# A change to a kernel

A Trainium2 kernel in raw Bass. Each change is traced through the code before it is run; then its result is given, and at the end why.

## The inputs

From the reference program:

~~~python
kernel_name = 'mk_seq_postln_d2_jaxref_r8_32e182'
~~~

The reference program's inputs, by name, type and shape:

~~~text
L0_attn_x: float32 [4, 1024, 128]
L0_attn_qkv_w: float32 [128, 384]
L0_attn_qkv_b: float32 [384]
L0_attn_out_w: float32 [128, 128]
L0_attn_out_b: float32 [128]
L0_attn_g_attn: float32 [128]
L0_attn_b_attn: float32 [128]
L0_attn_g1: float32 [128]
L0_attn_b1: float32 [128]
L0_attn_g2: float32 [128]
L0_attn_b2: float32 [128]
L0_attn_w_ctx: float32 [128, 128]
L0_attn_w_x: float32 [128, 128]
L0_attn_b_inl: float32 [128]
L0_attn_ff_w1: float32 [128, 512]
L0_attn_ff_b1: float32 [512]
L0_attn_ff_w2: float32 [512, 128]
L0_attn_ff_b2: float32 [128]
L0_ffn_weight: float32 [128, 128]
L0_ffn_disha: float32 [64, 128]
L1_attn_Wqkv: float32 [128, 384]
L1_attn_bqkv: float32 [384]
L1_attn_Wout: float32 [128, 128]
L1_attn_bout: float32 [128]
L1_ffn_W1: float32 [128, 512]
L1_ffn_b1: float32 [512]
L1_ffn_W2: float32 [512, 128]
L1_ffn_b2: float32 [128]
~~~

## The kernel

This version passes the check below. Parts that the changes do not touch are left out, as marked.

~~~python
import concourse.bass as bass
from concourse import mybir
from contextlib import ExitStack
F32 = mybir.dt.float32
BF16 = mybir.dt.bfloat16
ALU = mybir.AluOpType
ACT = mybir.ActivationFunctionType
AX_X = mybir.AxisListType.X
P = 128
B, SEQ, D = 4, 1024, 128
H, HD = 16, 8
FF = 512
# ... lines 13 to 15 left out
TOK = B * SEQ
TILES = TOK // P
BANK = 512
CH = 512
CT = CH // P
NCH = 4
NLOOP = TOK // (CH * NCH)
# ... lines 23 to 35 stand in the diff
               ("lin", D), ("dis", D), ("q1", D), ("k1", D), ("v1", D), ("o1", D), ("g1", FF), ("g2", FF)):
    W_AT[_n] = (_at, _w)
# ... lines 38 to 42 left out
R_AT = {n: i for i, n in enumerate(("bv0", "fb2", "bv1", "bo1", "hb2"))}
def chunk_tiles(it, c):
    return bass.ds((it * NCH + c) * CT, CT)
# ... lines 46 to 55 left out
def stage_semaphores(nc, ctx, prefix, taken):
    def sem(n):
        taken.append(ctx.enter_context(nc.semaphore(f"{prefix}_{n}")))
        return taken[-1]
    return sem
def retire(nc, taken):
    with nc.Block() as block:
        @block.sync
# ... lines 64 to 70 stand in the diff
    first_of = [min(n for n, s in enumerate(steps) if s[0] == qh) for qh in range(QH)]
    last_of = [max(n for n, s in enumerate(steps) if s[0] == qh) for qh in range(QH)]
    heads_of = [((0, 1, 2, 3),) if CH - lo <= BANK // 2 else ((0, 1), (2, 3)) for _, _, lo in steps]
    exp_before = [sum(len(x) for x in heads_of[:n]) for n in range(NS + 1)]
    NE = exp_before[NS]
    diagonal = [causal and kt * P >= qh * CH for qh, kt, _ in steps]
# ... lines 77 to 84 stand in the diff
    beside, at = [], 0
    for m in range(NG * NS):
        upto = at
# ... lines 88 to 92 left out
        at = upto
# ... lines 94 to 97 left out
    for m in range(NG * NS):
        for r, k in beside[m]:
            if k == NU - 1:
                at = m + 1
                while through[at]:
                    at += 1
                through[at].append(("max", r))
    def batch_schedule(last):
        keep = (lambda r: r < NG) if last else (lambda r: True)
# ... lines 107 to 119 stand in the diff
        negm = sb("negm", [P, GH * QT], F32)
        msp = sb("msp", [GH * QT, 3, P], BF16)
        mres = sb("mres", [GH * QT, 2, P], F32)
# ... lines 123 to 125 left out
        ps = ctx.enter_context(nc.psum_tensor(f"{name}_ps", [P, 8 * BANK], F32))
        s_ps = [ps[:, n * BANK:(n + 1) * BANK] for n in range(2)]
# ... lines 128 to 137 stand in the diff
        keyed = sem("keyed")
        exped = sem("exped")
# ... lines 140 to 148 left out
        max_split = sem("max_split")
        max_stored = sem("max_stored")
# ... lines 151 to 166 stand in the diff
                sp.dma_start(mine.rearrange("s r c -> r s c"), msp[:, :, :]).then_inc(max_stored, 16)
                sp.wait_ge(max_stored, 16 * (g + 1))
                sp.dma_start(Qs[u][MROW:MROW + 3, :, :].rearrange("p h (t c) -> p (h t) c", c=P), mine)\
                    .then_inc(max_rows[u], 16)
            def body(b, u, ahead):
# ... lines 172 to 184 stand in the diff
                    body(b, u, NG)
            for u in range(NG):
                body(B - 1, u, NG - 1 - u)
        @block.gpsimd
        def _(pool):
            def values(b, u):
                pool.tensor_copy(vs[u % 2][:, :, :, 0:HD],
                                 v_tm[:, bass.ds(b * QT, QT), u * GH * HD:(u + 1) * GH * HD]
                                 .rearrange("p t (h d) -> p t h d", d=HD)).then_inc(v_ready, 1)
            def body(b, u, more):
                g = NG * b + u
                for n, (qh, kt, lo) in enumerate(steps):
# ... lines 197 to 199 left out
                    if diagonal[n]:
                        pool.wait_ge(masked, FREE + ND * g + sum(diagonal[:n]))
                        pool.wait_ge(exped, 2 * FREE + NE * g + exp_before[n + 1])
                        pool.tensor_tensor(held[:, 0:1], held[:, 1:2], held[:, 1:2], ALU.mult)
                        blk = pT[(u * NS + n) % PRING][:, :, lo:lo + P]
# ... lines 205 to 211 stand in the diff
            pool.wait_ge(v_clear, 2)
            for i in range(2):
                pool.memset(vs[i][:, :, :, HD:HD + 1], 1.0).then_inc(v_clear, 1)
# ... lines 215 to 222 left out
        def _(act):
            def evacuate(g, qh):
                act.wait_ge(weighed, PRING + NS * g + last_of[qh] + 1)
                act.wait_ge(turned, FREE + QH * g + qh)
                act.activation(outT[:, :], pv_ps, ACT.Copy).then_inc(evacuated, 1)
            with act.Fori(0, B) as b:
                due = None
                for m in range(NG * NS):
                    g, n = NG * b + m // NS, m % NS
                    qh, kt, lo = steps[n]
                    act.wait_ge(weighed, NS * NG * b + m + 1)
                    for e, hs in enumerate(heads_of[n]):
                        k = exp_before[n] + e
                        act.wait_ge(keyed, NE * g + k + 1)
                        src = st_ps[k % 2].rearrange("p (h c) -> p h c", h=len(hs))[:, :, 0:CH - lo]
                        act.activation(pT[m % PRING][:, hs[0]:hs[-1] + 1, lo:CH], src, ACT.Exp, scale=SCALE)\
                            .then_inc(exped, 1)
                    if due:
                        evacuate(*due)
                    due = (g, qh) if n == last_of[qh] else None
                evacuate(*due)
        @block.vector
        def _(dve):
            def reduce(g, r, k):
                h, qt, part, at, w = units[k]
# ... lines 248 to 258 left out
            def split(g, turns):
                src = t_ps[0:GH * QT, 0:P]
                dve.wait_ge(max_turned, g + 1)
                if not isinstance(g, int) or g:
                    dve.wait_ge(max_stored, 16 * g)
                dve.tensor_copy(msp[:, 0, :], src).then_inc(max_part, 1)
                dve.wait_ge(max_part, 3 * g + 1)
                dve.tensor_tensor(mres[:, 0, :], src, msp[:, 0, :], ALU.subtract).then_inc(turn_read, 1)
                dve.wait_ge(turn_read, turns + 1)
                dve.tensor_copy(msp[:, 1, :], mres[:, 0, :]).then_inc(max_part, 1)
                dve.wait_ge(max_part, 3 * g + 2)
                dve.tensor_tensor(mres[:, 1, :], mres[:, 0, :], msp[:, 1, :], ALU.subtract).then_inc(max_part, 1)
                dve.wait_ge(max_part, 3 * g + 3)
                dve.tensor_copy(msp[:, 2, :], mres[:, 1, :]).then_inc(max_split, 1)
            def norm(b, u, qh):
                half = QH * (NG * b + u) + qh
                src = t_ps.rearrange("p (t h c) -> p t h c", t=CT, h=GH)
                dve.wait_ge(turned, FREE + half + 1)
                dve.reciprocal(rc[:, :, :], src[:, :, :, HD]).then_inc(recips, 1)
                dve.wait_ge(recips, half + 1)
                dst = attn_tm[:, bass.ds(b * QT + qh * CT, CT), u * GH * HD:(u + 1) * GH * HD]
# ... lines 280 to 282 left out
            def batch(b, last):
                units_at, turns_at = batch_schedule(last)
                turns = 1 + TURNS * b
                for m in range(NG * NS + 2):
# ... lines 287 to 291 left out
                        turns = turns + 1
                    for r, k in units_at[m] if m < NG * NS else ():
# ... lines 294 to 303 stand in the diff
            dve.memset(negm[:, :], 0.0).then_inc(turned, FREE)
            for started, count in ((exped, 2 * FREE), (weighed, PRING), (evacuated, FREE), (turned, FREE)):
# ... lines 306 to 316 left out
        def _(pe):
            def score(g, r, k):
                h, qt, part, at, w = units[k]
# ... lines 320 to 371 left out
            def batch(b, last):
                units_at, turns_at = batch_schedule(last)
                turns = 1 + TURNS * b
                for m in range(NG * NS + 2):
# ... lines 376 to 384 left out
                    for i, (piece, *args) in enumerate(pieces):
                        piece(*args)
                        for r, k in todo[len(todo) * i // len(pieces):len(todo) * (i + 1) // len(pieces)]:
                            if k == 0:
                                pe.wait_ge(loaded[r % NG], LOADS * (b + r // NG + 1))
                            score(NG * b + r, r, k)
# ... lines 391 to 397 stand in the diff
            pe.wait_ge(loaded[1], LOADS)
            for k in range(LEAD):
# ... lines 400 to 405 left out
class Norm:
    def __init__(self, ctx, nc, taken, name, roots):
        def sb(n, shape):
            return ctx.enter_context(nc.sbuf_tensor(f"{name}_{n}", shape, F32))
        sem = stage_semaphores(nc, ctx, name, taken)
        self.eps, self.neg_half = roots
        self.bst, self.mv = sb("bst", [P, NCH, CT, 6]), sb("mv", [P, NCH, CT, 2])
        self.ve, self.rs = sb("ve", [P, NCH, CT]), sb("rs", [P, NCH, CT])
        self.stats_in, self.mean_var, self.eps_added, self.rooted, self.done = (
            sem(n) for n in ("stats_in", "mean_var", "eps_added", "rooted", "done"))
    def on_vector(self, dve, n0, before, src, dst):
        def stats(c):
            for t in range(CT):
                last = dve.bn_stats(self.bst[:, c, t, :], src(c)[:, t, :])
            last.then_inc(self.stats_in, 1)
        def mean(c):
            for t in range(CT):
                last = dve.bn_aggr(self.mv[:, c, t, :], self.bst[:, c, t, :])
            last.then_inc(self.mean_var, 1)
        def scale(c):
            dve.wait_ge(self.rooted, n0 + c + 1)
            for t in range(CT):
                last = dve.tensor_scalar(dst(c)[:, t, :], src(c)[:, t, :], self.mv[:, c, t, 0:1],
                                         self.rs[:, c, t:t + 1], ALU.subtract, ALU.mult)
            last.then_inc(self.done, 1)
        for c in range(NCH):
            if c >= 2:
                dve.wait_ge(self.stats_in, n0 + c - 1)
            before(c)
            stats(c)
            if c >= 2:
                mean(c - 2)
        for c in range(NCH):
            if c < 2:
                dve.wait_ge(self.stats_in, n0 + NCH - 1 + c)
            scale(c)
            if c < 2:
                mean(NCH - 2 + c)
# ... lines 444 to 454 left out
def tokens_out(pe, bank, src, weight):
    for t in range(CT):
# ... lines 457 to 469 stand in the diff
        self.rest1 = [sem("q_rest1"), sem("k_rest1")]
# ... lines 471 to 477 stand in the diff
                n = NCH * it + c
# ... lines 479 to 502 stand in the diff
            for c in range(NCH):
                act.wait_ge(self.rest1[s], NCH * it + c + 1)
                act.activation(self.part[s][:, c, 1, :], self.x32[s][:, c, :], ACT.Copy)\
                    .then_inc(self.second[s], 1)
    def rest(self, eng, s, it):
        for c in range(NCH):
            eng.wait_ge(self.first[s], NCH * it + c + 1)
            eng.tensor_tensor(self.x32[s][:, c, :], self.x32[s][:, c, :], self.part[s][:, c, 0, :], ALU.subtract)\
                .then_inc(self.rest1[s], 1)
        for c in range(NCH):
            eng.wait_ge(self.second[s], NCH * it + c + 1)
            eng.tensor_tensor(self.part[s][:, c, 2, :], self.x32[s][:, c, :], self.part[s][:, c, 1, :],
                              ALU.subtract).then_inc(self.parted[s], 1)
    def values(self, dve, it, bank):
        for c in range(NCH):
            dve.wait_ge(self.v_mm, NCH * it + c + 1)
            dve.tensor_tensor(self.v_tm[:, chunk_tiles(it, c), :], bank[4 + c].rearrange("p (t f) -> p t f", f=P),
# ... lines 520 to 563 stand in the diff
                    act.activation(xT[:, c, :], bank[c], ACT.Identity, bias=C("b_attn"), scale=C("g_attn"))\
                        .then_inc(x_ready, 1)
# ... lines 566 to 573 stand in the diff
        @block.tensor
        def _(pe):
# ... lines 576 to 603 stand in the diff
             "at_ready at_turned aT_ready c_mm cT_ready c_turned x1_ready n1_turned xs_ready z_ready tanhed lagged "
             "sped moved xs_turned xb_ready x2_ready xx_ready n2_turned hT_ready f_mm gelued o_mm x3_ready y1_turned "
             "y1T_ready lin_mm y2p_ready y2_turned y2T_ready y2_kept").split())
# ... lines 607 to 622 stand in the diff
                for k in range(ITERS):
# ... lines 624 to 630 left out
                for c in range(NCH):
                    pool.wait_ge(x2_ready, n0 + c + 1)
                    pool.wait_ge(xb_ready, n0 + c + 1)
                    pool.tensor_tensor(xx[:, c, :], xx[:, c, :], x2[:, c, :], ALU.add).then_inc(xx_ready, 1)
# ... lines 635 to 638 left out
                for c in range(NCH):
                    ln4.root(pool, n0 + c, c)
# ... lines 641 to 653 stand in the diff
                    act.activation(cT[:, c, :], bank[4 + c], ACT.Identity, bias=C("bo0")).then_inc(cT_ready, 1)
# ... lines 655 to 658 left out
                for k in range(ITERS):
                    for c in range(NCH):
                        m = (ITERS * it + k) * NCH + c
                        act.wait_ge(z_ready, m + 1)
                        act.activation(u[:, c, :], bank[c], ACT.Tanh, bias=C("b_inl")).then_inc(tanhed, 1)
# ... lines 664 to 674 left out
                for c in range(NCH):
                    act.wait_ge(y1_turned, n0 + c + 1)
                    act.activation(hT[:, c, :], bank[4 + c], ACT.Copy).then_inc(y1T_ready, 1)
                for c in range(NCH):
# ... lines 679 to 689 stand in the diff
                    dve.wait_ge(c_turned, n0 + c + 1)
# ... lines 691 to 696 stand in the diff
                        m = (ITERS * it + k) * NCH + c
# ... lines 698 to 704 left out
                def before_ln2(c):
                    dve.wait_ge(xs_turned, n0 + c + 1)
                    dve.tensor_tensor(x2[:, c, :], bank[4 + c], x1[:, c, :], ALU.add).then_inc(x2_ready, 1)
                    dve.wait_ge(x2_ready, n0 + c + 1)
                norm(ln2, n0, before_ln2, x2, n_tm)
                def before_ln3(c):
                    dve.wait_ge(o_mm, n0 + c + 1)
                    dve.wait_ge(xx_ready, n0 + c + 1)
                    dve.tensor_tensor(x3[:, c, :], bank[c], xx[:, c, :], ALU.add).then_inc(x3_ready, 1)
                    dve.wait_ge(x3_ready, n0 + c + 1)
                norm(ln3, n0, before_ln3, x3, y1)
                def before_ln4(c):
                    dve.wait_ge(lin_mm, n0 + c + 1)
                    dve.tensor_tensor(y2p[:, c, :], bank[c], y1[:, c, :], ALU.add).then_inc(y2p_ready, 1)
# ... lines 719 to 722 left out
        @block.tensor
        def _(pe):
            with pe.Fori(0, NLOOP) as it:
# ... lines 726 to 736 stand in the diff
                    turn(pe, bank[c], cT[:, c, :], ident).then_inc(c_turned, 1)
                for c in range(NCH):
                    pe.wait_ge(ln1.done, n0 + c + 1)
                    turn(pe, bank[4 + c], n_tm[:, c, :], ident).then_inc(n1_turned, 1)
                for c in range(NCH):
                    pe.wait_ge(xs_ready, n0 + c + 1)
                    pe.matmul(bank[c], W("ctx"), cT[:, c, :], start=True, stop=False)
                    pe.matmul(bank[c], W("x"), xs[:, c, :], start=False, stop=True).then_inc(z_ready, 1)
# ... lines 745 to 752 left out
                for c in range(NCH):
                    pe.wait_ge(moved, (ITERS * it + ITERS - 1) * NCH + c + 1)
                    turn(pe, bank[4 + c], xs[:, c, :], ident).then_inc(xs_turned, 1)
                for c in range(NCH):
                    pe.wait_ge(ln2.done, n0 + c + 1)
# ... lines 758 to 776 left out
                for c in range(NCH):
                    pe.wait_ge(ln3.done, n0 + c + 1)
                    turn(pe, bank[4 + c], y1[:, c, :], ident).then_inc(y1_turned, 1)
                for c in range(NCH):
                    pe.wait_ge(y1T_ready, n0 + c + 1)
                    tokens_out(pe, bank[c], hT[:, c, :], w_lin).then_inc(lin_mm, 1)
                for c in range(NCH):
                    pe.wait_ge(ln4.done, n0 + c + 1)
                    turn(pe, bank[4 + c], y2[:, c, :], ident).then_inc(y2_turned, 1)
                qkv.pe(pe, it, y2T_ready, hT, bank)
def last_stage(nc, taken, W, C, R, out, x_tm, attn_tm, ident, roots):
    with ExitStack() as ctx:
# ... lines 789 to 796 stand in the diff
         x4_ready) = (sem(n) for n in ("at_ready at_turned aT_ready o_mm xb_ready x1_ready yb_ready y3_turned "
                                       "hT_ready f_mm relued d_mm x4_ready").split())
        stored = [sem(f"stored{c}") for c in range(NCH)]
# ... lines 800 to 812 stand in the diff
                n0 = NCH * it
                for c in range(NCH):
                    pool.tensor_tensor(rows(xb[:, c, :]), x_tm[:, chunk_tiles(it, c), :],
                                       R("bo1").unsqueeze(1).to_broadcast([P, CT, P]), ALU.add)\
                        .then_inc(xb_ready, 1)
                for c in range(NCH):
                    ln5.root(pool, n0 + c, c)
                for c in range(NCH):
                    pool.wait_ge(ln5.done, n0 + c + 1)
                    pool.tensor_tensor(rows(yb[:, c, :]), rows(y3[:, c, :]),
                                       R("hb2").unsqueeze(1).to_broadcast([P, CT, P]), ALU.add)\
                        .then_inc(yb_ready, 1)
                for c in range(NCH):
# ... lines 826 to 834 stand in the diff
                    act.wait_ge(at_turned, n0 + c + 1)
                    act.activation(aT[:, c, :], bank[c], ACT.Copy).then_inc(aT_ready, 1)
                for c in range(NCH):
                    act.wait_ge(y3_turned, n0 + c + 1)
                    act.activation(hT[:, c, :], bank[c], ACT.Copy).then_inc(hT_ready, 1)
                for c in range(NCH):
# ... lines 841 to 853 stand in the diff
                    dve.wait_ge(o_mm, n0 + c + 1)
                    dve.wait_ge(xb_ready, n0 + c + 1)
                    dve.tensor_tensor(x1[:, c, :], bank[4 + c], xb[:, c, :], ALU.add).then_inc(x1_ready, 1)
# ... lines 857 to 886 stand in the diff
                                             W("g2")[:, j * P:(j + 1) * P], start=j == 0, stop=j == 3)
                    last.then_inc(d_mm, 1)
                pe.wait_ge(x1_ready, n0 + NCH)
                for c in range(NCH):
# ... lines 891 to 916 stand in the diff
        ident_bf = sb("ident_bf", [P, P], BF16)
        mask_neg = sb("mask_neg", [P, P], BF16)
        roots = [sb("eps", [P, CT]), sb("neg_half", [P, CT])]
        def W(n):
            at, width = W_AT[n]
            return w_sb[:, at:at + width]
        def C(n):
# ... lines 924 to 943 stand in the diff
                pool.memset(mask_neg[:, :], 0.0).then_inc(blank, 1)
                pool.memset(roots[0][:, :], EPS)
                pool.memset(roots[1][:, :], -0.5)
                pool.wait_ge(blank, 2)
                pool.affine_select(out=ident[:, :], in_=ident[:, :], compare_op=ALU.not_equal, fill=1.0, base=0,
                                   pattern=[[-1, P]], channel_multiplier=1).then_inc(cut_out, 1)
                pool.affine_select(out=mask_neg[:, :], in_=mask_neg[:, :], compare_op=ALU.is_ge, fill=-3.0e38, base=0,
# ... lines 951 to 970 stand in the diff
    import concourse.bacc as bacc
# ... lines 972 to 986 left out
    w_pack = np.concatenate([
# ... lines 988 to 992 left out
    c_pack = np.stack([
# ... lines 994 to 996 left out
    r_pack = np.stack([bv0, a["L0_attn_ff_b2"], bv1, a["L1_attn_bout"], a["L1_ffn_b2"]])
    nc = bacc.Bacc("TRN2", target_bir_lowering=False, num_devices=1)
    arrays, args = {}, []
    for name, v in (("x", a["L0_attn_x"]), ("w_pack", w_pack), ("c_pack", c_pack), ("r_pack", r_pack)):
        v = np.ascontiguousarray(v)
        arrays[f"in_{name}"] = v
        args.append(nc.dram_tensor(f"in_{name}", v.shape, mb.dt.from_np(v.dtype), kind="ExternalInput").ap())
    args.append(nc.dram_tensor("out_0", (B, SEQ, D), mb.dt.float32, kind="ExternalOutput").ap())
# ... lines 1005 to 1007 left out
~~~

## The check

Each version is built for the chip and then run in the instruction-level simulator with its race detector on. The run must end, and the outputs must be finite and agree with the reference within bounds. A version can fail by a data race, a semaphore race, a deadlock, NaN or inf, wrong values, a read of memory that it has not written, or a refusal by the build. The simulator fills memory that was never written with NaN and refuses most reads of bytes that still belong to an earlier tile.

## Change 1, to the kernel above

~~~diff
--- before.py
+++ after.py
@@ -23,13 +23,24 @@
 QPART = (0, 0, 0, 1, 1, 2)
 KPART = (0, 1, 2, 0, 1, 0)
 NPROD = len(QPART)
-ROWS = NPROD * HD
+PARTS = 3
 MROW = 96
 GH = 4
 NG = H // GH
 QT = SEQ // P
 QH = SEQ // CH
 SCALE = 1.0 / float(HD) ** 0.5
+BF16_ONES = 1.0 + 0x3F80 / 2 ** 23
+FREE = 1
+def part_runs(order):
+    out = []
+    for j, part in enumerate(order):
+        if out and part == order[j - 1] + 1:
+            out[-1][2] += 1
+        else:
+            out.append([j, part, 1])
+    return out
+LOADS = 16 * (len(part_runs(QPART)) + len(part_runs(KPART)))
 W_AT = {}
 _at = 0
 for _n, _w in (("q0", D), ("k0", D), ("v0", D), ("o0", D), ("ctx", D), ("x", D), ("f1", FF), ("f2", FF),
@@ -64,7 +75,13 @@
         def _(sp):
             for s in taken:
                 sp.sem_clear(s)
-def attention(nc, taken, name, causal, scr_q, scr_k, scr_m, v_tm, attn_tm, ident, mask_neg, ident_bf):
+def load_group(sp, scr, slots, loaded, b, u):
+    for side, order in enumerate((QPART, KPART)):
+        for j, part, n in part_runs(order):
+            sp.dma_start(slots[side][u][j * HD:(j + n) * HD, :, :],
+                         scr[side][part * HD:(part + n) * HD, u * GH:(u + 1) * GH, bass.ds(b * SEQ, SEQ)])\
+                .then_inc(loaded[u], 16)
+def attention(nc, taken, name, causal, scr, scr_m, slots, loaded, written, v_tm, attn_tm, ident, mask_neg, ident_bf):
     steps = attention_steps(causal)
     units = score_units(causal)
     NS, NU = len(steps), len(units)
@@ -77,8 +94,7 @@
     ND = sum(diagonal)
     PRING = 4
     assert NE % 2 == 0 and NU % 2 == 0 and (NG * NS) % PRING == 0
-    LOADS = 2 * 16
-    LEAD = NU // 3 // 2 * 2
+    LEAD = NU // 4 // 2 * 2
     stream = [(1 + (LEAD + i) // NU, (LEAD + i) % NU) for i in range(NG * NU)]
     cost = [CH - steps[m % NS][2] for m in range(NG * NS)]
     weight = [units[k][4] + 64 for _, k in stream]
@@ -107,13 +123,11 @@
         return ([[x for x in b if keep(x[0])] for b in beside],
                 [[x for x in t if x[0] == "out" or keep(x[1])] for t in through])
     TURNS = sum(len(t) for t in through)
-    FREE = 1
     with ExitStack() as ctx:
         def sb(n, shape, dt):
             return ctx.enter_context(nc.sbuf_tensor(f"{name}_{n}", shape, dt))
         sem = stage_semaphores(nc, ctx, name, taken)
-        Qs = [sb(f"Qs{i}", [P, GH, SEQ], BF16) for i in range(NG)]
-        Ks = [sb(f"Ks{i}", [P, GH, SEQ], BF16) for i in range(NG)]
+        Qs, Ks = slots
         pT = [sb(f"pT{i}", [P, GH, CH], F32) for i in range(PRING)]
         vs = [sb(f"vs{i}", [P, QT, GH, 32], F32) for i in range(2)]
         negp = [sb(f"negp{i}", [P, GH * QT, 2], F32) for i in range(2)]
@@ -128,10 +142,6 @@
         st_ps = [ps[:, (2 + 2 * n) * BANK:(4 + 2 * n) * BANK] for n in range(2)]
         pv_ps = ps[:, 6 * BANK:7 * BANK]
         t_ps = ps[:, 7 * BANK:8 * BANK]
-        cleared = [sem(f"cleared{i}") for i in range(NG)]
-        ones_set = sem("ones_set")
-        negp_set = sem("negp_set")
-        loaded = [sem(f"loaded{i}") for i in range(NG)]
         max_rows = [sem(f"max_rows{i}") for i in range(NG)]
         scored = sem("scored")
         reduced = sem("reduced")
@@ -151,16 +161,8 @@
         v_clear = sem("v_clear")
         v_ready = sem("v_ready")
         block = ctx.enter_context(nc.Block())
-        def clear(eng, slots):
-            for u in slots:
-                for t in (Qs[u], Ks[u]):
-                    eng.memset(t[:, :, :].rearrange("p h t -> p (h t)").bitcast(F32), 0.0).then_inc(cleared[u], 1)
         @block.sync
         def _(sp):
-            def load(b, u):
-                for scr, slot in ((scr_q, Qs[u]), (scr_k, Ks[u])):
-                    sp.dma_start(slot[0:ROWS, :, :],
-                                 scr[:, u * GH:(u + 1) * GH, bass.ds(b * SEQ, SEQ)]).then_inc(loaded[u], 16)
             def put_max(g, u):
                 sp.wait_ge(max_split, g + 1)
                 mine = scr_m[:, bass.ds(g * GH * QT, GH * QT), :]
@@ -172,13 +174,11 @@
                 g = NG * b + u
                 if ahead >= 3:
                     sp.wait_ge(keyed, NE * g + 1)
-                    load(b + (u + 3) // NG, (u + 3) % NG)
+                    load_group(sp, scr, slots, loaded, b + (u + 3) // NG, (u + 3) % NG)
                 if ahead >= 1:
                     put_max(g + 1, (u + 1) % NG)
-            for u in range(3):
-                sp.wait_ge(cleared[u], 2)
-                load(0, u)
-            sp.wait_ge(cleared[3], 2)
+            for c in range(NCH):
+                sp.wait_ge(written[c], 2 * 16 * NLOOP + FREE)
             put_max(0, 0)
             with sp.Fori(0, B - 1) as b:
                 for u in range(NG):
@@ -205,7 +205,6 @@
                         pool.affine_select(out=blk, in_=blk, compare_op=ALU.is_ge, fill=0.0, base=0,
                                            pattern=[[0, GH], [1, P]], channel_multiplier=-1)\
                             .then_inc(masked, 1)
-            clear(pool, (2, 3))
             pool.memset(held[:, :], 0.0).then_inc(masked, FREE)
             for i in range(2):
                 pool.memset(vs[i][:, :, :, :], 0.0).then_inc(v_clear, 1)
@@ -294,10 +293,6 @@
                         reduce(NG * b + r, r, k)
                 for what in turns_at[-1]:
                     norm(b, what[1], what[2])
-            clear(dve, (0, 1))
-            for u in range(NG):
-                dve.wait_ge(cleared[u], 2)
-                dve.memset(Ks[u][MROW:MROW + 3, :, :], 1.0).then_inc(ones_set, 1)
             dve.memset(negp[0][:, :, 1], 3.0e38).then_inc(exped, 2 * FREE)
             dve.memset(negp[1][:, :, 1], 3.0e38).then_inc(weighed, PRING)
             dve.memset(rc[:, :, :], 0.0).then_inc(evacuated, FREE)
@@ -391,7 +386,6 @@
                     for what in turns_at[m]:
                         through_bank(b, what, turns)
                         turns = turns + 1
-            pe.wait_ge(ones_set, NG)
             pe.wait_ge(loaded[0], LOADS)
             for k in range(NU):
                 score(0, 0, k)
@@ -457,13 +451,11 @@
         last = pe.matmul(bank[:, t * P:(t + 1) * P], src[:, t * P:(t + 1) * P], weight, start=True, stop=True)
     return last
 class Qkv:
-    def __init__(self, ctx, nc, taken, name, wq, wk, wv, bq, bk, bv, scr_q, scr_k, v_tm, x32):
-        def sb(n, shape, dt):
-            return ctx.enter_context(nc.sbuf_tensor(f"{name}_{n}", shape, dt))
+    def __init__(self, ctx, nc, taken, name, wq, wk, wv, bq, bk, bv, scr, slots, loaded, written, v_tm, x32, part):
         sem = stage_semaphores(nc, ctx, name, taken)
         self.w, self.wv = (wq, wk), wv
-        self.b, self.bv, self.scr, self.v_tm, self.x32 = (bq, bk), bv, (scr_q, scr_k), v_tm, x32
-        self.part = [sb(f"part{i}", [P, NCH, 3, CH], BF16) for i in range(2)]
+        self.b, self.bv, self.scr, self.v_tm, self.x32 = (bq, bk), bv, scr, v_tm, x32
+        self.part, self.slots, self.loaded, self.written = part, slots, loaded, written
         self.mm = [sem("q_mm"), sem("k_mm")]
         self.ev = [sem("q_ev"), sem("k_ev")]
         self.first = [sem("q_first"), sem("k_first")]
@@ -471,7 +463,6 @@
         self.second = [sem("q_second"), sem("k_second")]
         self.parted = [sem("q_parted"), sem("k_parted")]
         self.v_mm, self.v_ev = sem("v_mm"), sem("v_ev")
-        self.written = [sem(f"written{c}") for c in range(NCH)]
     def pe(self, pe, it, ready, src, bank):
         for s in range(2):
             for c in range(NCH):
@@ -479,24 +470,24 @@
                 if s == 0:
                     pe.wait_ge(ready, n + 1)
                 if s == 0:
-                    pe.wait_ge(self.v_ev, NCH * it)
+                    pe.wait_ge(self.v_ev, FREE + NCH * it)
                 pe.matmul(bank[4 + c if s == 0 else c], self.w[s], src[:, c, :], start=True, stop=True)\
                     .then_inc(self.mm[s], 1)
         for c in range(NCH):
-            pe.wait_ge(self.ev[0], NCH * it + c + 1)
+            pe.wait_ge(self.ev[0], FREE + NCH * it + c + 1)
             tokens_out(pe, bank[4 + c], src[:, c, :], self.wv).then_inc(self.v_mm, 1)
     def act(self, act, it, bank):
         for s in range(2):
             for c in range(NCH):
                 n = NCH * it + c
                 act.wait_ge(self.mm[s], n + 1)
-                act.wait_ge(self.parted[s], NCH * it)
+                act.wait_ge(self.parted[s], FREE + NCH * it)
                 act.activation(self.x32[s][:, c, :], bank[4 + c if s == 0 else c], ACT.Identity, bias=self.b[s])\
                     .then_inc(self.ev[s], 1)
         for s in range(2):
             for c in range(NCH):
-                act.wait_ge(self.ev[s], NCH * it + c + 1)
-                act.wait_ge(self.written[c], 2 * NPROD * 16 * it)
+                act.wait_ge(self.ev[s], FREE + NCH * it + c + 1)
+                act.wait_ge(self.written[c], FREE + 2 * 16 * it)
                 act.activation(self.part[s][:, c, 0, :], self.x32[s][:, c, :], ACT.Copy)\
                     .then_inc(self.first[s], 1)
         for s in range(2):
@@ -520,44 +511,52 @@
                               self.bv.unsqueeze(1).to_broadcast([P, CT, P]), ALU.add).then_inc(self.v_ev, 1)
     def write(self, sp, it):
         for c in range(NCH):
-            for s, order in enumerate((QPART, KPART)):
-                sp.wait_ge(self.parted[s], NCH * it + c + 1)
-                for j, part in enumerate(order):
-                    dst = self.scr[s][j * HD:(j + 1) * HD, :, bass.ds((it * NCH + c) * CH, CH)]
-                    sp.dma_start(dst.rearrange("d h t -> (d h) t"), self.part[s][:, c, part, :])\
-                        .then_inc(self.written[c], 16)
-    def end(self, sp):
+            for s in range(2):
+                sp.wait_ge(self.parted[s], FREE + NCH * it + c + 1)
+                dst = self.scr[s][:, :, bass.ds((it * NCH + c) * CH, CH)]
+                sp.dma_start(dst.rearrange("(j d) h t -> (d h) j t", d=HD), self.part[s][:, c, :, :])\
+                    .then_inc(self.written[c], 16)
+    def on_sync(self, sp):
         for c in range(NCH):
-            sp.wait_ge(self.written[c], 2 * NPROD * 16 * NLOOP)
+            sp.sem_inc(self.written[c], FREE)
+        with sp.Fori(0, NLOOP - 1) as it:
+            self.write(sp, it)
+        for c in range(SEQ // CH):
+            sp.wait_ge(self.written[c], FREE + 2 * 16 * (NLOOP - 1))
+        for u in range(NG - 1):
+            load_group(sp, self.scr, self.slots, self.loaded, 0, u)
+        self.write(sp, NLOOP - 1)
 def rows(t):
     return t.rearrange("p (t f) -> p t f", f=P)
 def banks(ps):
     return [ps[:, n * BANK:(n + 1) * BANK] for n in range(8)]
-def first_stage(nc, taken, W, C, R, scr_q, scr_k, x_tm, v_tm, ident, roots):
+def first_stage(nc, taken, W, C, R, scr, slots, loaded, written, x_in, x_tm, v_tm, ident, roots):
     with ExitStack() as ctx:
         def sb(n, shape=(P, NCH, CH), dt=F32):
             return ctx.enter_context(nc.sbuf_tensor(f"a_{n}", list(shape), dt))
         sem = stage_semaphores(nc, ctx, "a", taken)
+        part = [sb(f"part{i}", (P, NCH, PARTS, CH), BF16) for i in range(2)]
         n_tm, xT, q32, k32 = sb("n_tm"), sb("xT"), sb("q32"), sb("k32")
         bank = banks(ctx.enter_context(nc.psum_tensor("a_ps", [P, 8 * BANK], F32)))
         ln = Norm(ctx, nc, taken, "a_ln", roots)
         qkv = Qkv(ctx, nc, taken, "a_qkv", W("q0"), W("k0"), W("v0"), C("bq0"), C("bk0"), R("bv0"),
-                  scr_q, scr_k, v_tm, (q32, k32))
+                  scr, slots, loaded, written, v_tm, (q32, k32), part)
         n_turned, x_ready = sem("n_turned"), sem("x_ready")
         block = ctx.enter_context(nc.Block())
         @block.sync
         def _(sp):
-            with sp.Fori(0, NLOOP) as it:
-                qkv.write(sp, it)
-            qkv.end(sp)
+            qkv.on_sync(sp)
         @block.gpsimd
         def _(pool):
+            pool.sem_inc(qkv.parted[1], FREE)
             with pool.Fori(0, NLOOP) as it:
                 for c in range(NCH):
                     ln.root(pool, NCH * it + c, c)
                 qkv.rest(pool, 1, it)
         @block.scalar
         def _(act):
+            act.sem_inc(qkv.ev[0], FREE)
+            act.sem_inc(qkv.ev[1], FREE)
             with act.Fori(0, NLOOP) as it:
                 for c in range(NCH):
                     act.wait_ge(n_turned, NCH * it + c + 1)
@@ -566,8 +565,12 @@
                 qkv.act(act, it, bank)
         @block.vector
         def _(dve):
+            dve.sem_inc(qkv.v_ev, FREE)
+            dve.sem_inc(qkv.parted[0], FREE)
             with dve.Fori(0, NLOOP) as it:
-                ln.on_vector(dve, NCH * it, lambda c: None, lambda c: x_tm[:, chunk_tiles(it, c), :],
+                def before(c):
+                    dve.wait_ge(x_in[c * CH // SEQ], 16 * (it + 1))
+                ln.on_vector(dve, NCH * it, before, lambda c: x_tm[:, chunk_tiles(it, c), :],
                              lambda c: rows(n_tm[:, c, :]))
                 qkv.values(dve, it, bank)
                 qkv.rest(dve, 0, it)
@@ -576,28 +579,34 @@
             with pe.Fori(0, NLOOP) as it:
                 for c in range(NCH):
                     pe.wait_ge(ln.done, NCH * it + c + 1)
-                    pe.wait_ge(qkv.ev[1], NCH * it)
+                    pe.wait_ge(qkv.ev[1], FREE + NCH * it)
                     turn(pe, bank[c], n_tm[:, c, :], ident).then_inc(n_turned, 1)
                 qkv.pe(pe, it, x_ready, xT, bank)
-def middle_stage(nc, taken, W, C, R, scr_q, scr_k, x_tm, v_tm, attn_tm, ident, roots, wx_step, w_lin):
+def middle_stage(nc, taken, W, C, R, scr, slots, loaded, written, x_tm, v_tm, attn_tm, ident, roots,
+                 wx_step, w_lin):
     with ExitStack() as ctx:
         def sb(n, shape=(P, NCH, CH), dt=F32):
             return ctx.enter_context(nc.sbuf_tensor(f"m_{n}", list(shape), dt))
         sem = stage_semaphores(nc, ctx, "m", taken)
-        at = u = sb("at_u")
-        aT = t = sb("aT_t")
+        pool3 = ctx.enter_context(nc.sbuf_tensor("m_n_x2_xx", [P, 3, NCH, CH], F32))
+        n_tm = pool3[:, 0, :, :]
+        x2 = y2p = pool3[:, 1, :, :]
+        xx = pool3[:, 2, :, :]
+        parts = pool3[:, :, :, :].rearrange("p a c t -> p (a c t)").bitcast(BF16)
+        parts = parts.rearrange("p (s c j t) -> p s c j t", s=2, c=NCH, j=PARTS)
+        part = [parts[:, s, :, :, :] for s in range(2)]
+        both = ctx.enter_context(nc.sbuf_tensor("m_u_t", [P, 2, NCH, CH], F32))
+        at = u = both[:, 0, :, :]
+        aT = t = both[:, 1, :, :]
+        hh = [both[:, i, :, :] for i in range(2)]
         cT = hT = sb("cT_hT")
         x1 = x3 = sb("x1_x3")
-        n_tm = sb("n_tm")
         xs = y1 = sb("xs_y1")
         w = y2 = sb("w_y2")
-        x2 = y2p = sb("x2_y2p")
-        xx = sb("xx")
-        hh = [sb(f"hh{i}", (P, 4, CH)) for i in range(2)]
         bank = banks(ctx.enter_context(nc.psum_tensor("m_ps", [P, 8 * BANK], F32)))
         ln1, ln2, ln3, ln4 = (Norm(ctx, nc, taken, f"m_ln{i}", roots) for i in range(1, 5))
         qkv = Qkv(ctx, nc, taken, "m_qkv", W("q1"), W("k1"), W("v1"), C("bq1"), C("bk1"), R("bv1"),
-                  scr_q, scr_k, v_tm, (hh[0], hh[1]))
+                  scr, slots, loaded, written, v_tm, (hh[0], hh[1]), part)
         (at_ready, at_turned, aT_ready, c_mm, cT_ready, c_turned, x1_ready, n1_turned, xs_ready, z_ready,
          tanhed, lagged, sped, moved, xs_turned, xb_ready, x2_ready, xx_ready, n2_turned, hT_ready, f_mm, gelued,
          o_mm, x3_ready, y1_turned, y1T_ready, lin_mm, y2p_ready, y2_turned, y2T_ready, y2_kept) = (sem(n) for n in (
@@ -607,16 +616,18 @@
         block = ctx.enter_context(nc.Block())
         @block.sync
         def _(sp):
-            with sp.Fori(0, NLOOP) as it:
-                qkv.write(sp, it)
-            qkv.end(sp)
+            qkv.on_sync(sp)
         @block.gpsimd
         def _(pool):
+            pool.sem_inc(qkv.parted[1], FREE)
             with pool.Fori(0, NLOOP) as it:
                 n0 = NCH * it
                 for c in range(NCH):
                     ln1.root(pool, n0 + c, c)
                 for c in range(NCH):
+                    for i in range(NCH):
+                        if c == 0:
+                            pool.wait_ge(written[i], FREE + 2 * 16 * it)
                     pool.tensor_tensor(rows(xx[:, c, :]), x_tm[:, chunk_tiles(it, c), :],
                                        R("fb2").unsqueeze(1).to_broadcast([P, CT, P]), ALU.add)\
                         .then_inc(xb_ready, 1)
@@ -641,13 +652,17 @@
                 qkv.rest(pool, 1, it)
         @block.scalar
         def _(act):
+            act.sem_inc(qkv.ev[0], FREE)
+            act.sem_inc(qkv.ev[1], FREE)
             with act.Fori(0, NLOOP) as it:
                 n0 = NCH * it
                 for c in range(NCH):
+                    act.wait_ge(qkv.parted[0], FREE + n0)
                     act.activation(rows(at[:, c, :]), attn_tm[:, chunk_tiles(it, c), :], ACT.Copy)\
                         .then_inc(at_ready, 1)
                 for c in range(NCH):
                     act.wait_ge(at_turned, n0 + c + 1)
+                    act.wait_ge(qkv.parted[1], FREE + n0)
                     act.activation(aT[:, c, :], bank[c], ACT.Copy).then_inc(aT_ready, 1)
                 for c in range(NCH):
                     act.wait_ge(c_mm, n0 + c + 1)
@@ -679,11 +694,14 @@
                     act.wait_ge(y2_turned, n0 + c + 1)
                     act.activation(hT[:, c, :], bank[4 + c], ACT.Copy).then_inc(y2T_ready, 1)
                     act.activation(x_tm[:, chunk_tiles(it, c), :], rows(y2[:, c, :]), ACT.Copy).then_inc(y2_kept, 1)
+                act.wait_ge(ln4.done, n0 + NCH)
                 qkv.act(act, it, bank)
         @block.vector
         def _(dve):
             def norm(ln, n0, before, src, dst):
                 ln.on_vector(dve, n0, before, lambda c: rows(src[:, c, :]), lambda c: rows(dst[:, c, :]))
+            dve.sem_inc(qkv.v_ev, FREE)
+            dve.sem_inc(qkv.parted[0], FREE)
             with dve.Fori(0, NLOOP) as it:
                 n0 = NCH * it
                 def before_ln1(c):
@@ -691,6 +709,8 @@
                     dve.tensor_tensor(rows(x1[:, c, :]), rows(bank[c]), x_tm[:, chunk_tiles(it, c), :], ALU.add)\
                         .then_inc(x1_ready, 1)
                     dve.wait_ge(x1_ready, n0 + c + 1)
+                for c in range(NCH):
+                    dve.wait_ge(written[c], FREE + 2 * 16 * it)
                 norm(ln1, n0, before_ln1, x1, n_tm)
                 for k in range(ITERS):
                     for c in range(NCH):
@@ -726,11 +746,11 @@
                 n0 = NCH * it
                 for c in range(NCH):
                     pe.wait_ge(at_ready, n0 + c + 1)
-                    pe.wait_ge(qkv.ev[1], n0)
+                    pe.wait_ge(qkv.ev[1], FREE + n0)
                     turn(pe, bank[c], at[:, c, :], ident).then_inc(at_turned, 1)
                 for c in range(NCH):
                     pe.wait_ge(aT_ready, n0 + c + 1)
-                    pe.wait_ge(qkv.v_ev, n0)
+                    pe.wait_ge(qkv.v_ev, FREE + n0)
                     pe.matmul(bank[4 + c], W("o0"), aT[:, c, :], start=True, stop=True).then_inc(c_mm, 1)
                 for c in range(NCH):
                     pe.wait_ge(cT_ready, n0 + c + 1)
@@ -789,8 +809,8 @@
         def sb(n, shape=(P, NCH, CH), dt=F32):
             return ctx.enter_context(nc.sbuf_tensor(f"e_{n}", list(shape), dt))
         sem = stage_semaphores(nc, ctx, "e", taken)
-        at, aT, xb, x1, y3, yb, hT, x4, y4 = (sb(n) for n in "at aT xb x1 y3 yb hT x4 y4".split())
-        hh = [sb(f"hh{i}", (P, 4, CH)) for i in range(2)]
+        xb, x1, y3, yb, hT, x4, y4 = (sb(n) for n in "xb x1 y3 yb hT x4 y4".split())
+        at, aT = hh = sb("at_hh0"), sb("aT_hh1")
         bank = banks(ctx.enter_context(nc.psum_tensor("e_ps", [P, 8 * BANK], F32)))
         ln5, ln6 = (Norm(ctx, nc, taken, f"e_ln{i}", roots) for i in (5, 6))
         (at_ready, at_turned, aT_ready, o_mm, xb_ready, x1_ready, yb_ready, y3_turned, hT_ready, f_mm, relued, d_mm,
@@ -800,13 +820,15 @@
         block = ctx.enter_context(nc.Block())
         @block.sync
         def _(sp):
+            for c in range(NCH):
+                sp.sem_inc(stored[c], FREE)
             with sp.Fori(0, NLOOP) as it:
                 for c in range(NCH):
                     sp.wait_ge(ln6.done, NCH * it + c + 1)
                     sp.dma_start(out.rearrange("b (n p) d -> p (b n) d", p=P)[:, chunk_tiles(it, c), :],
                                  rows(y4[:, c, :])).then_inc(stored[c], 16)
             for c in range(NCH):
-                sp.wait_ge(stored[c], 16 * NLOOP)
+                sp.wait_ge(stored[c], FREE + 16 * NLOOP)
         @block.gpsimd
         def _(pool):
             with pool.Fori(0, NLOOP) as it:
@@ -826,9 +848,11 @@
                     ln6.root(pool, n0 + c, c)
         @block.scalar
         def _(act):
+            act.sem_inc(relued, FREE)
             with act.Fori(0, NLOOP) as it:
                 n0 = NCH * it
                 for c in range(NCH):
+                    act.wait_ge(d_mm, FREE + n0)
                     act.activation(rows(at[:, c, :]), attn_tm[:, chunk_tiles(it, c), :], ACT.Copy)\
                         .then_inc(at_ready, 1)
                 for c in range(NCH):
@@ -841,13 +865,14 @@
                     for j in range(4):
                         act.wait_ge(f_mm, 4 * (n0 + c) + j + 1)
                         if c >= 2:
-                            act.wait_ge(d_mm, n0 + c - 1)
+                            act.wait_ge(d_mm, FREE + n0 + c - 1)
                         act.activation(hh[c % 2][:, j, :], bank[4 + j], ACT.Relu, bias=C(f"h{j}"))\
                             .then_inc(relued, 1)
         @block.vector
         def _(dve):
             def norm(ln, n0, before, src, dst):
                 ln.on_vector(dve, n0, before, lambda c: rows(src[:, c, :]), lambda c: rows(dst[:, c, :]))
+            dve.sem_inc(x4_ready, FREE)
             with dve.Fori(0, NLOOP) as it:
                 n0 = NCH * it
                 def before_ln5(c):
@@ -857,30 +882,31 @@
                     dve.wait_ge(x1_ready, n0 + c + 1)
                 norm(ln5, n0, before_ln5, x1, y3)
                 def before_ln6(c):
-                    dve.wait_ge(d_mm, n0 + c + 1)
+                    dve.wait_ge(d_mm, FREE + n0 + c + 1)
                     dve.wait_ge(yb_ready, n0 + c + 1)
                     dve.tensor_tensor(x4[:, c, :], bank[c], yb[:, c, :], ALU.add).then_inc(x4_ready, 1)
-                    dve.wait_ge(x4_ready, n0 + c + 1)
-                for c in range(NCH):
-                    dve.wait_ge(stored[c], 16 * it)
+                    dve.wait_ge(x4_ready, FREE + n0 + c + 1)
+                for c in range(NCH):
+                    dve.wait_ge(stored[c], FREE + 16 * it)
                 norm(ln6, n0, before_ln6, x4, y4)
         @block.tensor
         def _(pe):
+            pe.sem_inc(d_mm, FREE)
             with pe.Fori(0, NLOOP) as it:
                 n0 = NCH * it
                 for c in range(NCH):
                     pe.wait_ge(at_ready, n0 + c + 1)
-                    pe.wait_ge(x4_ready, n0)
+                    pe.wait_ge(x4_ready, FREE + n0)
                     turn(pe, bank[c], at[:, c, :], ident).then_inc(at_turned, 1)
                 for c in range(NCH):
                     pe.wait_ge(aT_ready, n0 + c + 1)
-                    pe.wait_ge(relued, 4 * n0)
+                    pe.wait_ge(relued, FREE + 4 * n0)
                     tokens_out(pe, bank[4 + c], aT[:, c, :], W("o1")).then_inc(o_mm, 1)
                 for c in range(NCH):
                     pe.wait_ge(ln5.done, n0 + c + 1)
                     turn(pe, bank[c], y3[:, c, :], ident).then_inc(y3_turned, 1)
                 def down(c):
-                    pe.wait_ge(relued, 4 * (n0 + c) + 4)
+                    pe.wait_ge(relued, FREE + 4 * (n0 + c) + 4)
                     for i in range(CT):
                         for j in range(4):
                             last = pe.matmul(bank[c][:, i * P:(i + 1) * P], hh[c % 2][:, j, i * P:(i + 1) * P],
@@ -891,26 +917,29 @@
                     pe.wait_ge(hT_ready, n0 + c + 1)
                     for j in range(4):
                         if c:
-                            pe.wait_ge(relued, 4 * (n0 + c - 1) + j + 1)
+                            pe.wait_ge(relued, FREE + 4 * (n0 + c - 1) + j + 1)
                         pe.matmul(bank[4 + j], W("g1")[:, j * P:(j + 1) * P], hT[:, c, :], start=True, stop=True)\
                             .then_inc(f_mm, 1)
                     if c:
                         down(c - 1)
                 down(NCH - 1)
 def two_layer_kernel(nc, x, w_pack, c_pack, r_pack, out):
-    scr = [nc.dram_tensor(f"scr_{n}", [ROWS, H, TOK], BF16, kind="Internal").ap() for n in ("q0", "k0", "q1", "k1")]
+    scr = [nc.dram_tensor(f"scr_{n}", [PARTS * HD, H, TOK], BF16, kind="Internal").ap() for n in ("q0", "k0", "q1", "k1")]
     scr_m = [nc.dram_tensor(f"scr_m{i}", [3, B * H * QT, P], BF16, kind="Internal").ap() for i in range(2)]
     with ExitStack() as ctx:
         def sb(n, shape, dt=F32):
             return ctx.enter_context(nc.sbuf_tensor(n, shape, dt))
         def sem(n):
             return ctx.enter_context(nc.semaphore(n))
+        def words(t):
+            return t.rearrange("p h t -> p (h t)").bitcast(F32)
         x_tm = sb("x_tm", [P, TILES, D])
         v_tm = sb("v_tm", [P, TILES, D])
         attn_tm = sb("attn_tm", [P, TILES, D])
         w_sb = sb("w_sb", [P, W_COLS])
         c_sb = sb("c_sb", [P, len(C_AT)])
         r_sb = sb("r_sb", [P, len(R_AT), D])
+        slots = [[sb(f"{side}s{u}", [P, GH, SEQ], BF16) for u in range(NG)] for side in "QK"]
         wx_step = sb("wx_step", [P, D])
         w_lin = sb("w_lin", [P, D])
         ident = sb("ident", [P, P])
@@ -924,20 +953,27 @@
             return c_sb[:, C_AT[n]:C_AT[n] + 1]
         def R(n):
             return r_sb[:, R_AT[n], :]
-        x_in, w_in, small_in, blank, cut_out = (sem(n) for n in "x_in w_in small_in blank cut_out".split())
+        w_first_in, w_in, small_in, blank, cut_out, cleared = (sem(n) for n in (
+            "w_first_in w_in small_in blank cut_out cleared").split())
+        x_in = [sem(f"x_in{i}") for i in range(B // NLOOP)]
+        loaded = [[sem(f"loaded{layer}_{u}") for u in range(NG)] for layer in range(2)]
+        written = [[sem(f"written{layer}_{c}") for c in range(NCH)] for layer in range(2)]
+        W_FIRST = 3 * D
         with nc.Block() as block:
             @block.sync
             def _(sp):
-                sp.dma_start(c_sb[:, :], c_pack).then_inc(small_in, 16)
-                sp.dma_start(r_sb[:, :, :], r_pack.unsqueeze(0).to_broadcast([P, len(R_AT), D])).then_inc(small_in, 16)
                 for b in range(B):
                     sp.dma_start(x_tm[:, b * QT:(b + 1) * QT, :],
-                                 x[b, :, :].rearrange("(n p) d -> p n d", p=P)).then_inc(x_in, 16)
-                sp.wait_ge(small_in, 32)
-                sp.wait_ge(x_in, 16 * B)
+                                 x[b, :, :].rearrange("(n p) d -> p n d", p=P)).then_inc(x_in[b % len(x_in)], 16)
+                sp.dma_start(w_sb[:, W_FIRST:], w_pack[:, W_FIRST:]).then_inc(w_in, 16)
             @block.scalar
             def _(act):
-                act.dma_start(w_sb[:, :], w_pack).then_inc(w_in, 16)
+                act.dma_start(c_sb[:, :], c_pack).then_inc(small_in, 16)
+                act.dma_start(w_sb[:, 0:W_FIRST], w_pack[:, 0:W_FIRST]).then_inc(w_first_in, 16)
+                act.dma_start(r_sb[:, :, :], r_pack.unsqueeze(0).to_broadcast([P, len(R_AT), D]))\
+                    .then_inc(small_in, 16)
+                act.wait_ge(w_first_in, 16)
+                act.wait_ge(small_in, 32)
             @block.gpsimd
             def _(pool):
                 pool.memset(ident[:, :], 0.0).then_inc(blank, 1)
@@ -951,20 +987,29 @@
                                    pattern=[[-1, P]], channel_multiplier=1).then_inc(cut_out, 1)
             @block.vector
             def _(dve):
+                for u in range(NG):
+                    for side in range(2):
+                        dve.memset(words(slots[side][u][:, :, :]), 0.0).then_inc(cleared, 1)
                 dve.wait_ge(cut_out, 1)
                 dve.tensor_copy(ident_bf[:, :], ident[:, :])
+                for u in range(NG):
+                    dve.wait_ge(cleared, 2 * (u + 1))
+                    dve.memset(words(slots[1][u][MROW:MROW + 3, :, :]), BF16_ONES)
+        taken = []
+        first_stage(nc, taken, W, C, R, scr[0:2], slots, loaded[0], written[0], x_in, x_tm, v_tm, ident[:, :], roots)
+        attention(nc, taken, "l0", True, scr[0:2], scr_m[0], slots, loaded[0], written[0], v_tm, attn_tm,
+                  ident[:, :], mask_neg[:, :], ident_bf[:, :])
+        retire(nc, taken)
+        with nc.Block() as block:
+            @block.vector
+            def _(dve):
                 dve.wait_ge(w_in, 16)
                 dve.tensor_scalar(wx_step[:, :], W("x"), DT * DT, None, ALU.mult)
                 dve.tensor_tensor(w_lin[:, :], W("lin"), W("dis"), ALU.add)
-        taken = []
-        first_stage(nc, taken, W, C, R, scr[0], scr[1], x_tm, v_tm, ident[:, :], roots)
-        attention(nc, taken, "l0", True, scr[0], scr[1], scr_m[0], v_tm, attn_tm, ident[:, :], mask_neg[:, :],
-                  ident_bf[:, :])
-        retire(nc, taken)
-        middle_stage(nc, [], W, C, R, scr[2], scr[3], x_tm, v_tm, attn_tm, ident[:, :], roots, wx_step[:, :],
-                     w_lin[:, :])
-        attention(nc, [], "l1", False, scr[2], scr[3], scr_m[1], v_tm, attn_tm, ident[:, :], mask_neg[:, :],
-                  ident_bf[:, :])
+        middle_stage(nc, [], W, C, R, scr[2:4], slots, loaded[1], written[1], x_tm, v_tm, attn_tm, ident[:, :],
+                     roots, wx_step[:, :], w_lin[:, :])
+        attention(nc, [], "l1", False, scr[2:4], scr_m[1], slots, loaded[1], written[1], v_tm, attn_tm,
+                  ident[:, :], mask_neg[:, :], ident_bf[:, :])
         last_stage(nc, [], W, C, R, out, x_tm, attn_tm, ident[:, :], roots)
 def kernel(**inputs):
     import numpy as np
~~~

### Trace

1. The diff in order.
- Constants: `ROWS` goes; `PARTS`, `BF16_ONES`, `FREE`, `part_runs` and `LOADS` arrive.
- Attention: slots, `loaded` and `written` come from outside; `load_group` makes several DMAs; `LEAD` shrinks; slot clearing moves.
- `Qkv`: scratch holds 3 parts, one DMA per side and chunk; `FREE` offsets; `on_sync` preloads slots.
- First stage: `x_in` waits move into `before`.
- Middle stage: `part` overlays `n_tm`, `x2`, `xx`; `hh` overlays `at/u` and `aT/t`.
- Last stage: `hh` overlays `at`, `aT`; offsets.
- Top: split weight load, two `x_in` semaphores, slot memsets, later `wx_step` and `w_lin`.

2. Run counts. `QPART=(0,0,0,1,1,2)` gives [0,0,1], [1,0,1], [2,0,2], [4,1,2]: four. `KPART=(0,1,2,0,1,0)` gives [0,0,3], [3,0,2], [5,0,1]: three. `LOADS=112`, and `load_group` raises `loaded[u]` by 7 × 16. Destination rows are 0..47 in both sides, each once. PE waits for whole multiples of 112. A reload of slot u−1 waits for `keyed >= NE*g+1`, which follows all keyed matmuls of group g−1. The counts agree.

3. Scratch write. `dst` is [24,16,512] viewed as (d h) j t = [128,3,512]; the source `part[s][:, c, :, :]` is [128,3,512]. The (d h) merge has strides 16·TOK and TOK, which collapse. Two DMAs raise `written[c]` by 32 per trip. With NLOOP=2, the in-stage loop runs trip 0; the sync queue then waits 33 on chunks 0 and 1. `load_group` reads tokens 0..1023, exactly those chunks. Trip 1 follows, and attention waits 65 on all four. ScalarE refills `part` in trip 1 only after 33, so trips on one `written[c]` do not overlap.

4. Slots. Each is memset to zero, counted by `cleared`; the K rows 96..98 are then set after `2*(u+1)`. `1.0 + 0x3F80/2**23` is the word 0x3F803F80, two bf16 ones. The block ends before the first stage loads. Layer 1 keeps the zero and one rows, because loads touch only rows 0..47 and max rows. Whether any omitted line still names `ROWS` cannot be read here.

5. `FREE` offsets. `ev[0]`, `ev[1]` start at 1 by ScalarE, `v_ev` and `parted[0]` by VectorE, `parted[1]` by GpSimd, `written` by sync. Printed waits are all shifted. In the last stage `relued`, `d_mm`, `x4_ready` and `stored` are too: trip 0 `relued >= 1`, down(0) waits 5, trip 1 starts at 17. Each initial increment comes from the engine that later produces that semaphore or issues its DMAs. No count is short by one.

6. Middle overlay. `pool3` is 24576 bytes; `part[0]` covers 0..12287 and `part[1]` 12288..24575. `n_tm` is 0..8191, `x2` 8192..16383, `xx` 16384..24575. Can ScalarE fill parts while `y2p` is still read? It waits `ln4.done >= n0+NCH`, raised after the last scale read; `xx` and `n_tm` were consumed earlier in that chain. In trip 1 VectorE waits `written[c] >= 33` for all c before `norm(ln1...)`, and GpSimd waits for all four before writing `xx`. `at` and `aT` wait on `parted[0]` and `parted[1]`, which follow the last reads of `hh[0]` and `hh[1]`. The overlay closes on the printed lines.

7. Space in the middle stage, bytes per partition. Three token buffers 49152, `w_sb` 14336, `r_sb` 2560, slots 65536, `wx_step` and `w_lin` 1024, identities and mask 1024, roots 32, `c_sb` about 100: about 133764. Stage: 24576 + 16384 + 32768 = 73728, and four norms at 640 = 2560. The total is about 210052. The Trainium skill (SBUF) gives about 208 KiB usable, 212992. It fits by nearly 3 KB. The last stage has 7 × 8192 + 16384 = 73728 too, with two norms, so it is smaller.

8. Weights. `W_FIRST=384` covers q0, k0, v0; ScalarE waits for them and for both small loads before the block ends. The rest is waited through `w_in` before the middle stage. No first-stage operand lies beyond column 384.

9. `x_in`. The list has `B // NLOOP = 2` entries, and the loop issues
`x[b, :, :]...).then_inc(x_in[b % len(x_in)], 16)`
for b = 0..3 with no wait. Batches 0 and 2 share `x_in[0]`; 1 and 3 share `x_in[1]`. The old wait `x_in 16 * B` is gone, so the block end does not cover these DMAs.

10. The consumer is `dve.wait_ge(x_in[c * CH // SEQ], 16 * (it + 1))`. Trip 0, c=0 or 1: `x_in[0] >= 16`, then `bn_stats` reads batch 0. Trip 0, c=2 or 3: `x_in[1] >= 16`, batch 1. Trip 1 waits for 32, which is complete. Is 16 proof that batch 0 landed? Both DMAs of `x_in[0]` are in flight and give 32 increments in total. For example, 12 from batch 0 and 4 from batch 2 also make 16.

11. Could the shared sync queue order them? The Trainium skill (DMA: Bandwidth & Descriptors) says 16 engines finish independently, completion is not FIFO per issuing engine, and two DMAs in flight on one semaphore can pass the earlier threshold early; it reports stale partitions from that. No printed line holds DMA b=2 until `x_in[0]` reaches 16. The suspicion stands: increments of different DMAs can meet the same wait, and the read of `x_tm` rests on it.

12. Weighing. Counts, overlays, space and `FREE` offsets close. The open fault is the partial wait on `x_in`, at VectorE's first wait of the first stage. The detector would name the wait that mixed increments can satisfy, before any value suffers. The remaining chance of passing is that the detector treats DMAs of one queue as completing in order. The forecast is a semaphore race.

Verdict before the run: it fails with a semaphore race (chance of passing: 24 in 100).

### Result

The version failed with a semaphore race.

~~~text
SemaphoreRace: DVE (I-15665) waits for semaphore $106 x_in0 >= 16, which can be met by SP (I-52) (incremented it to 16) and also by SP (I-54) (incremented it to 32): on hardware the wait may pass after either.
~~~

## Trying a fix

Steps 9 to 11 found it: `x_in0 >= 16` on DVE (I-15665) can be met by SP I-52 (b=0, to 16) or I-54 (b=2, to 32). The repair must issue b=2 and b=3 only after the first DMA on the same semaphore has landed.

~~~diff
--- before.py
+++ after.py
@@ -964,4 +964,6 @@
             def _(sp):
                 for b in range(B):
+                    if b >= len(x_in):
+                        sp.wait_ge(x_in[b % len(x_in)], 16 * (b // len(x_in)))
                     sp.dma_start(x_tm[:, b * QT:(b + 1) * QT, :],
                                  x[b, :, :].rearrange("(n p) d -> p n d", p=P)).then_inc(x_in[b % len(x_in)], 16)
~~~

SP waits for 16 on `x_in[0]` before b=2 and on `x_in[1]` before b=3, so the later increments follow the ones DVE counts at 16, and trip 1 waits for the full 32. No wait forms a cycle, because b=0 and b=1 are issued first. The counts stay 16 and 32, and no space is added. The main risk is a second fault in the overlays or `FREE` offsets that this report hid; the printed lines show none. Chance of passing: 77 in 100.

The patched version passed the check.

The run confirms that this order clears the race report and brings in no other fault that the check finds; it was not run on a chip. The patch cures the fault. Load 2 no longer overlaps load 0, though it may still overlap load 1; load 3 overlaps neither 0 nor 1. The `w_sb` load on the same queue is held back too. "The repair must issue" is too strong: one semaphore per batch, with the later pair started at `FREE` and waited for at `FREE + 16 * it` by VectorE, would likely also do, untested.

## Why change 1 failed

Before the change, `sp.wait_ge(x_in, 16 * B)` held the end of the block until all four loads had landed, so no intermediate count was waited on. The deciding rule is in the Trainium skill's page on DMA bandwidth and descriptors: the engines of a DMA finish independently, so increments of a later DMA can fill an earlier one's count. On a chip `bn_stats` could read parts of batch 0 in `x_tm` that have not landed (not run there).

The trace in hindsight. The forecast was right. Steps 9 to 11 decided it: the shared index, the threshold 16 with two DMAs in flight, and no hold on b = 2.

Step 6 says the overlay "closes on the printed lines", but matmuls and turns between `ln2.done` and `ln3.done` are left out, so the last reads of `n_tm` are not all printed. Nor are all the last uses of `u` and `t` before the left-out lines that fill `hh` on the same bytes.

The pass of the patched version settles, for the simulator, the doubts on space, `FREE` offsets, `LOADS` = 112 and any leftover use of `ROWS`. The message of the failing version settles step 12's doubt: the detector does not take the DMAs of one queue to complete in order.

To carry over. When a change replaces a wait for all loads by thresholds for each part, check that no two DMAs in flight share a semaphore whose intermediate value is waited on; give each its own semaphore, or order the later DMA's increments after the ones that the wait counts or after the wait itself, for example by a wait of the issuer before the next DMA.
